# Vector-engine accumulation of the layer-2 products reworked to two running sums with one per-operation semaphore, plus a new order for the startup loads

A Trainium2 kernel in raw Bass, reviewed for correctness before it was run.

## The reference

~~~python
import numpy as np
import jax
import jax.numpy as jnp
def _softmax(x, axis=-1):
    return jax.nn.softmax(x, axis=axis)
def _gelu(x):
    return jax.nn.gelu(x, approximate=True)
def _silu(x):
    return jax.nn.silu(x)
def _sigmoid(x):
    return jax.nn.sigmoid(x)
def _layernorm(x, axis=-1, eps=1e-05):
    m = jnp.mean(x, axis=axis, keepdims=True)
    v = jnp.var(x, axis=axis, keepdims=True)
    return (x - m) / jnp.sqrt(v + eps)
def _scatter_add(tgt, idx, src, axis=0):
    return tgt.at[idx].add(src)
def _segment_sum(src, seg, n):
    return jax.ops.segment_sum(src, seg, n)
kernel_name = 'mk_rec_standalone_d1_rec_r8_0b0195'
def setup_inputs(seed: int=0):
    np.random.seed(seed)
    _w = jnp.asarray
    def _rec_inputs():
        import jax
        import jax.numpy as jnp
        _rk = jax.random.key(seed)
        r_inputs = -0.000849101 + 1.0004 * jax.random.normal(jax.random.fold_in(_rk, 1), (512, 39, 16), jnp.float32)
        return r_inputs
    r_inputs = _rec_inputs()
    def _L0_rec_setup():
        import jax, jax.numpy as jnp
        import numpy as np
        B, F0, D = (256, 39, 16)
        CROSS = [128, 128, 128]
        key = jax.random.key(seed)
        k0, k1, k2, k3 = jax.random.split(key, 4)
        inputs = jax.random.normal(k0, (B, F0, D), dtype=jnp.float32)
        f0 = jax.random.normal(k1, (F0 * F0, CROSS[0]), dtype=jnp.float32) * 0.05
        f1 = jax.random.normal(k2, (CROSS[0] * F0, CROSS[1]), dtype=jnp.float32) * 0.05
        f2 = jax.random.normal(k3, (CROSS[1] * F0, CROSS[2]), dtype=jnp.float32) * 0.05
        return {'inputs': inputs, 'f0': f0, 'f1': f1, 'f2': f2}
    _L0_rec_all = _L0_rec_setup()
    _L0_rec_in = {k: v for k, v in _L0_rec_all.items() if k in ('f0', 'f1', 'f2')}
    del _L0_rec_all
    return {'r_inputs': r_inputs, 'L0_rec_f0': _L0_rec_in['f0'], 'L0_rec_f1': _L0_rec_in['f1'], 'L0_rec_f2': _L0_rec_in['f2']}
def reference(r_inputs, L0_rec_f0, L0_rec_f1, L0_rec_f2):
    import jax
    import jax.numpy as jnp
    def _L0_rec_ref(inputs, f0, f1, f2):
        import jax, jax.numpy as jnp
        import numpy as np
        B, F0, D = (256, 39, 16)
        CROSS = [128, 128, 128]
        filters = [f0, f1, f2]
        x0 = inputs
        xk = inputs
        outs = []
        for W in filters:
            b, f, d = x0.shape
            g = xk.shape[1]
            z = jnp.einsum('bfd,bgd->bfgd', x0, xk).reshape(b, f * g, d)
            cur = jnp.einsum('bpd,pm->bmd', z, W)
            outs.append(cur)
            xk = cur
        result = jnp.concatenate(outs, axis=1)
        return jnp.sum(result, axis=-1)
    y = _L0_rec_ref(r_inputs, L0_rec_f0, L0_rec_f1, L0_rec_f2)
    return y
_drawn_inputs = setup_inputs
def setup_inputs(seed=0):
    import zlib
    import numpy as np
    out = dict(_drawn_inputs(seed))
    spreads = {}
    factors = {}
    for name, (base, spread) in spreads.items():
        noise = np.random.default_rng([zlib.crc32(name.encode()), seed]).standard_normal(out[name].shape)
        drawn = base * np.exp(spread * noise) if base else spread * noise
        out[name] = jnp.asarray(drawn.astype(out[name].dtype))
    for name, factor in factors.items():
        out[name] = (out[name] * factor).astype(out[name].dtype)
    return out
~~~

## The kernel before

This version passed the check below.

~~~python
from contextlib import ExitStack
import concourse.bass as bass
from concourse import mybir
ALU = mybir.AluOpType
ACT = mybir.ActivationFunctionType
F32 = mybir.dt.float32
F32R = mybir.dt.float32r
AX_X = mybir.AxisListType.X
B, F, D, M = 512, 39, 16, 128
N = B * D
P = 128
CHUNK = 512
CHUNKS = N // CHUNK
TILE = 128
TPC = CHUNK // TILE
BT = TILE // D
BC = CHUNK // D
SHIFTS = F // 2 + 1
SPT = P // F
ROWS = SPT * F
PT = -(-SHIFTS // SPT)
F1 = F + 1
GF = 4
FV = 16
VG = [(f, GF) for f in range(0, FV, GF)]
SG = [(f, min(GF, F - f)) for f in range(FV, F, GF)]
NV, NS = len(VG), len(SG)
NG = NV + NS
IS_V = [0, 1, 0, 1, 0, 1, 0, 1, 0, 0]
GROUPS = []
for v in IS_V:
    GROUPS.append((v, sum(1 for k, _ in GROUPS if k == v)))
V_BANK = [0, 1, 2, 0, 1, 2, 0, 1]
S_BANK = [0, 1, 2, 0, 1, 2] * 2
RING = 3
ZR = 2
Z_AFTER = [0, 1, 2, 4, 5, 6, 8]
ZH_AFTER = [1, 3, 4, 7, 9, 10, 13]
ZL_AFTER = [1, 2, 4, 5, 6, 8, 9]
L1_AFTER = [4, 5, 6, 8, 9, 10, 12]
SUM_AFTER = 2
STORE_AFTER = 3
X1_AT = 5
X1H_AFTER = (TPC - 1) * NS + 1
STEPS = 6
PROD_FREE = [None, 1, 3, 2, 5, 4]
X1L_AFTER = (TPC - 1) * NV + 1
def rows_of(t):
    return F * min(SPT, SHIFTS - SPT * t)
def uses_back(places, i):
    return next(k for k in range(1, len(places) + 1) if places[(i - k) % len(places)] == places[i])
def cin(nc, xrows, xcols, xdiag, w0, w1, w2, yt):
    with ExitStack() as ctx:
        def sb(name, shape, dt=F32):
            return ctx.enter_context(nc.sbuf_tensor(name, shape, dt))
        def ps(name):
            return ctx.enter_context(nc.psum_tensor(name, [P, 512], F32))
        def sem(name):
            return ctx.enter_context(nc.semaphore(name))
        w1h = sb("w1h", [P, F * M], F32R)
        w1l = sb("w1l", [P, F * M], F32R)
        w2s = sb("w2s", [P, F * M])
        S = sb("S", [P, F1, B])
        early = S[:, :, :].rearrange("p f b -> p (f b)")
        w1raw = early[:, 0:F * M]
        w0pair = [early[0:ROWS, F * M + i * PT * M:F * M + (i + 1) * PT * M] for i in range(2)]
        w0sym = early[0:ROWS, F * M + 2 * PT * M:F * M + 3 * PT * M]
        w0h = sb("w0h", [ROWS, PT * M], F32R)
        w0l = sb("w0l", [ROWS, PT * M], F32R)
        xshift = [sb(f"xshift{t}", [ROWS, CHUNK]) for t in range(PT)]
        xbase = [sb(f"xbase{i}", [ROWS, CHUNK]) for i in range(2)]
        zh = [sb(f"zh{i}", [ROWS, CHUNK], F32R) for i in range(ZR)]
        zl = [sb(f"zl{i}", [ROWS, CHUNK], F32R) for i in range(ZR)]
        x1h = [sb(f"x1h{i}", [P, CHUNK], F32R) for i in range(2)]
        x1l = [sb(f"x1l{i}", [P, CHUNK], F32R) for i in range(2)]
        xcol = [sb(f"xcol{i}", [P, TPC * F]) for i in range(2)]
        xd = [sb(f"xd{i}", [P, BT * F1]) for i in range(2)]
        acc = [sb(f"acc{i}", [P, GF * M]) for i in range(2)]
        acc_half = sb("acc_half", [P, GF * M // 2])
        acc_sum = sb("acc_sum", [P, M])
        prod0 = [sb(f"prod0{i}", [P, GF * M]) for i in range(2)]
        prod_rest = sb("prod_rest", [P, NS - 1, GF * M])
        q = [sb(f"q{i}", [P, M]) for i in range(2)]
        x2 = [sb(f"x2{i}", [P, M]) for i in range(2)]
        y1 = sb("y1", [P, B])
        y3 = prod0[0][:, :]
        vbank = [ps(f"vbank{i}") for i in range(RING)]
        sbank = [ps(f"sbank{i}") for i in range(RING)]
        l1bank = ps("l1bank")
        Sbank = ps("Sbank")
        w0_loaded = sem("w0_loaded")
        w1_loaded = [sem(f"w1_loaded{i}") for i in range(NG)]
        w2_loaded = sem("w2_loaded")
        xshift_loaded = [sem(f"xshift_loaded{t}") for t in range(PT)]
        xbase_loaded = [sem(f"xbase_loaded{i}") for i in range(2)]
        xcol_loaded = [sem(f"xcol_loaded{i}") for i in range(2)]
        xd_loaded = [sem(f"xd_loaded{i}") for i in range(2)]
        w0sym_ready = sem("w0sym_ready")
        w0h_ready = sem("w0h_ready")
        w0l_ready = sem("w0l_ready")
        w1h_ready = sem("w1h_ready")
        w1l_ready = sem("w1l_ready")
        z_ready = sem("z_ready")
        zh_ready = sem("zh_ready")
        zl_ready = sem("zl_ready")
        l1_steps = sem("l1_steps")
        x1h_ready = sem("x1h_ready")
        x1l_ready = sem("x1l_ready")
        l1_free = sem("l1_free")
        v_full = sem("v_full")
        v_half = sem("v_half")
        v_done = sem("v_done")
        half_ready = sem("half_ready")
        sum_ready = sem("sum_ready")
        s_full = sem("s_full")
        s_done = sem("s_done")
        pool_step = sem("pool_step")
        q_ready = sem("q_ready")
        x2_ready = sem("x2_ready")
        S_full = sem("S_full")
        S_stored = sem("S_stored")
        y3_full = sem("y3_full")
        y3_ready = sem("y3_ready")
        y_stored = sem("y_stored")
        pieces = [VG[g] if v else SG[g] for v, g in GROUPS]
        def prod(j, g):
            return prod0[j % 2][:, :] if g == 0 else prod_rest[:, g - 1, :]
        def count(ck, per_chunk, more):
            return ck[0] * per_chunk + (ck[1] * per_chunk + more)
        def window(t, at):
            return bass.AP(xrows.tensor, at, [[N, rows_of(t) // F], [N, F], [1, CHUNK]])
        block = ctx.enter_context(nc.Block())
        @block.sync
        def _(sp):
            def at_column(ck, more):
                col = count(ck, CHUNK, more)
                return col if isinstance(col, int) else sp.snap(col)
            def load_shift(t, at):
                sp.dma_start(xshift[t][0:rows_of(t), :], window(t, at)).then_inc(xshift_loaded[t], 16)
            def load_base(par, ck):
                src = bass.AP(xrows.tensor, at_column(ck, 0), [[0, SPT], [N, F], [1, CHUNK]])
                sp.dma_start(xbase[par][:, :], src).then_inc(xbase_loaded[par], 16)
            def load_cols(par, ck):
                sp.dma_start(xcol[par][:, :], xcols[:, bass.ds(count(ck, TPC * F, 0), TPC * F)]) \
                  .then_inc(xcol_loaded[par], 16)
            def load_diag(par, tile):
                sp.dma_start(xd[par][:, :], xdiag[:, bass.ds(tile, BT * F1)]).then_inc(xd_loaded[par], 16)
            sp.dma_start(w0pair[0], w0[0, :, :]).then_inc(w0_loaded, 16)
            load_base(0, (0, 0))
            for t in range(0, PT, 2):
                load_shift(t, t * SPT * N)
            for i, (f, n) in enumerate(pieces):
                if i == NG // 2:
                    load_cols(0, (0, 0))
                if i % 2 == 0:
                    sp.dma_start(w1raw[:, f * M:(f + n) * M], w1[:, f * M:(f + n) * M]).then_inc(w1_loaded[i], 16)
            load_base(1, (1, 0))
            for t in range(PT):
                sp.wait_ge(l1_steps, t + 1)
                load_shift(t, t * SPT * N + CHUNK)
            load_cols(1, (1, 0))
            load_diag(0, 0)
            load_diag(1, BT * F1)
            sp.dma_start(w2s[:, :], w2[:, :]).then_inc(w2_loaded, 16)
            def chunk(ck, par, first=False, last=False, tail=False):
                if not first and not last:
                    sp.wait_ge(x2_ready, count(ck, TPC, 0))
                    load_cols(1 - par, (ck[0], ck[1] + 1))
                for j in range(TPC):
                    if not last and not tail:
                        if j == 0:
                            load_base(par, (ck[0], ck[1] + 2))
                        for t in range(PT):
                            if ZL_AFTER[t] // NV == j:
                                at = at_column((ck[0], ck[1] + 2), t * SPT * N)
                                sp.wait_ge(zl_ready, count(ck, PT, t + 1))
                                load_shift(t, at)
                    if not (first and j < 2):
                        sp.wait_ge(S_full, count(ck, TPC, j - 1))
                        load_diag(j % 2, count(ck, TPC * BT * F1, j * BT * F1))
            chunk((0, 0), 0, first=True)
            with sp.Fori(1, CHUNKS - 4, 2) as c:
                chunk((c, 0), 1)
                chunk((c, 1), 0)
            chunk((CHUNKS - 3, 0), 1)
            chunk((CHUNKS - 2, 0), 0, tail=True)
            chunk((CHUNKS - 1, 0), 1, last=True)
            sp.wait_ge(l1_free, CHUNKS)
            sp.dma_start(yt[0:M, :], y1[:, :]).then_inc(y_stored, 16)
            sp.wait_ge(S_stored, CHUNKS * TPC)
            sp.dma_start(yt[M:2 * M, :], S[:, F, :]).then_inc(y_stored, 16)
            sp.wait_ge(y3_ready, 1)
            sp.dma_start(yt[2 * M:3 * M, :], y3).then_inc(y_stored, 16)
            sp.wait_ge(y_stored, 3 * 16)
        @block.tensor
        def _(pe):
            def layer1_plain(t):
                r = rows_of(t)
                pe.wait_ge(z_ready, t + 1)
                pe.matmul(l1bank[:, :], w0sym[0:r, t * M:(t + 1) * M], xshift[t][0:r, :],
                          start=(t == 0), stop=(t == PT - 1)).then_inc(l1_steps, 1)
            def layer1(t, ck):
                r = rows_of(t)
                wc = slice(t * M, (t + 1) * M)
                pe.wait_ge(zl_ready, count(ck, PT, t + 1 - PT))
                h, l = zh[t % ZR][0:r, :], zl[t % ZR][0:r, :]
                pe.matmul(l1bank[:, :], w0h[0:r, wc], h, start=(t == 0), stop=False)
                pe.matmul(l1bank[:, :], w0h[0:r, wc], l, start=False, stop=False)
                pe.matmul(l1bank[:, :], w0l[0:r, wc], h, start=False, stop=(t == PT - 1)).then_inc(l1_steps, 1)
            def scores(ck, par, j, i, first):
                v, g = GROUPS[i]
                if v:
                    per, bank, places, full, done, (f, n) = NV, vbank, V_BANK, v_full, v_done, VG[g]
                else:
                    per, bank, places, full, done, (f, n) = NS, sbank, S_BANK, s_full, s_done, SG[g]
                g2 = per * (j % 2) + g
                back = uses_back(places, g2)
                if not (first and per * j + g < back):
                    pe.wait_ge(done, count(ck, per * TPC, per * j + g - back + 1))
                out = bank[places[g2]][:, 0:n * M]
                cols = slice(j * TILE, (j + 1) * TILE)
                wc = slice(f * M, (f + n) * M)
                if first and j == 0:
                    pe.wait_ge(w1l_ready, i + 1)
                if i % 2 == 0:
                    pe.matmul(out, x1h[par][:, cols], w1h[:, wc], start=True, stop=False)
                    pe.matmul(out, x1h[par][:, cols], w1l[:, wc], start=False, stop=False)
                    if j == 0 and i == 0:
                        pe.wait_ge(x1l_ready, count(ck, 1, 1))
                    pe.matmul(out, x1l[par][:, cols], w1h[:, wc], start=False, stop=True).then_inc(full, 1)
                else:
                    pe.matmul(out, x1l[par][:, cols], w1h[:, wc], start=True, stop=False)
                    pe.matmul(out, x1h[par][:, cols], w1h[:, wc], start=False, stop=False)
                    pe.matmul(out, x1h[par][:, cols], w1l[:, wc], start=False, stop=True).then_inc(full, 1)
            def sum_d(ck, j, only=False):
                par = j % 2
                pe.wait_ge(x2_ready, count(ck, TPC, j + 1))
                pe.wait_ge(xd_loaded[par], count(ck, 16 * TPC // 2, 16 * (j // 2 + 1)))
                if not only:
                    pe.wait_ge(S_stored, count(ck, TPC, j))
                pe.matmul(Sbank[:, 0:BT * F1], x2[par][:, :], xd[par][:, :], start=True, stop=True).then_inc(S_full, 1)
            def layer3(b0, b1, between=None):
                for f in range(F):
                    if between and f in between:
                        sum_d((CHUNKS - 1, 0), between[f])
                    mm = pe.matmul(l1bank[:, b0:b1], w2s[:, f * M:(f + 1) * M], S[:, f, b0:b1],
                                   start=(f == 0), stop=(f == F - 1))
                mm.then_inc(y3_full, 1)
            def chunk(ck, par, first=False, last=False):
                pe.wait_ge(x1h_ready, count(ck, 1, 1))
                for j in range(TPC):
                    for i, (v, g) in enumerate(GROUPS):
                        scores(ck, par, j, i, first)
                        if i == SUM_AFTER and not (first and j < 2):
                            sum_d(ck, j - 2, only=first and j == 2)
                        for t in range(PT):
                            if not last and v and L1_AFTER[t] == NV * j + g:
                                if t == 0 and first:
                                    pe.wait_ge(w0l_ready, 1)
                                if t == 0:
                                    pe.wait_ge(l1_free, count(ck, 1, 1))
                                layer1(t, (ck[0], ck[1] + 1))
            pe.wait_ge(w0sym_ready, 1)
            for t in range(PT):
                layer1_plain(t)
            chunk((0, 0), 0, first=True)
            with pe.Fori(1, CHUNKS - 2, 2) as c:
                chunk((c, 0), 1)
                chunk((c, 1), 0)
            chunk((CHUNKS - 1, 0), 1, last=True)
            pe.wait_ge(w2_loaded, 16)
            pe.wait_ge(S_stored, CHUNKS * TPC // 2)
            layer3(0, B // 2, between={F // 2: TPC - 2, F - F // 4: TPC - 1})
            pe.wait_ge(S_stored, CHUNKS * TPC)
            layer3(B // 2, B)
        @block.scalar
        def _(act):
            def split_x1(ck, par):
                act.wait_ge(l1_steps, count(ck, PT, PT))
                act.activation(x1h[par][:, :], l1bank[:, :], ACT.Copy).then_inc(x1h_ready, 1)
            def store_S(ck, j):
                act.wait_ge(S_full, count(ck, TPC, j + 1))
                act.activation(S[:, :, bass.ds(count(ck, BC, j * BT), BT)],
                               Sbank[:, 0:BT * F1].rearrange("p (b f) -> p f b", f=F1), ACT.Copy).then_inc(S_stored, 1)
            def heads(t, ck):
                r = rows_of(t)
                act.wait_ge(z_ready, count(ck, PT, t + 1))
                act.wait_ge(l1_steps, count(ck, PT, max(t - ZR + 1, 0)))
                act.activation(zh[t % ZR][0:r, :], xshift[t][0:r, :], ACT.Copy).then_inc(zh_ready, 1)
            def chunk(ck, par, first=False, last=False):
                act.wait_ge(xcol_loaded[par], count(ck, 8, 8 if par else 16))
                for j in range(TPC):
                    for g, (f0, n) in enumerate(SG):
                        if g == 0 and not (first and j < 2):
                            act.wait_ge(q_ready, count(ck, TPC, j - 1))
                        if g > 0 and not (first and j < 1):
                            act.wait_ge(pool_step, count(ck, TPC * STEPS, (j - 1) * STEPS + PROD_FREE[g]))
                        act.wait_ge(s_full, count(ck, NS * TPC, NS * j + g + 1))
                        for i in range(n):
                            op = act.activation(prod(j, g)[:, i * M:(i + 1) * M],
                                                sbank[S_BANK[NS * (j % 2) + g]][:, i * M:(i + 1) * M], ACT.Copy,
                                                scale=xcol[par][:, j * F + f0 + i:j * F + f0 + i + 1])
                        op.then_inc(s_done, 1)
                        if g == STORE_AFTER and not (first and j < 2):
                            store_S(ck, j - 2)
                        for t in range(PT):
                            if not last and ZH_AFTER[t] == NS * j + g:
                                heads(t, (ck[0], ck[1] + 1))
                        if not last and X1H_AFTER == NS * j + g:
                            split_x1((ck[0], ck[1] + 1), 1 - par)
            act.dma_start(w0pair[1], w0[1, :, :]).then_inc(w0_loaded, 16)
            for t in range(1, PT, 2):
                act.dma_start(xshift[t][0:rows_of(t), :], window(t, t * SPT * N)).then_inc(xshift_loaded[t], 16)
            for i, (f, n) in enumerate(pieces):
                if i % 2 == 1:
                    act.dma_start(w1raw[:, f * M:(f + n) * M], w1[:, f * M:(f + n) * M]).then_inc(w1_loaded[i], 16)
            for i, (f, n) in enumerate(pieces):
                act.wait_ge(w1_loaded[i], 16)
                act.activation(w1h[:, f * M:(f + n) * M], w1raw[:, f * M:(f + n) * M], ACT.Copy).then_inc(w1h_ready, 1)
                if i == X1_AT:
                    split_x1((0, 0), 0)
            act.wait_ge(w0sym_ready, 1)
            act.activation(w0h[:, :], w0sym, ACT.Copy).then_inc(w0h_ready, 1)
            chunk((0, 0), 0, first=True)
            with act.Fori(1, CHUNKS - 2, 2) as c:
                chunk((c, 0), 1)
                chunk((c, 1), 0)
            chunk((CHUNKS - 1, 0), 1, last=True)
            for j in range(TPC - 2, TPC):
                store_S((CHUNKS - 1, 0), j)
            act.wait_ge(y3_full, 2)
            act.activation(y3, l1bank[:, :], ACT.Copy).then_inc(y3_ready, 1)
        @block.vector
        def _(dve):
            def products(t, ck, par):
                r = rows_of(t)
                if t == 0:
                    dve.wait_ge(xbase_loaded[par], count(ck, 8, 8 if par else 16))
                dve.wait_ge(xshift_loaded[t], count(ck, 16, 16))
                dve.tensor_tensor(xshift[t][0:r, :], xbase[par][0:r, :], xshift[t][0:r, :], ALU.mult).then_inc(z_ready, 1)
            def rests(t, ck):
                r = rows_of(t)
                dve.wait_ge(zh_ready, count(ck, PT, t + 1 - PT))
                dve.tensor_tensor(zl[t % ZR][0:r, :], xshift[t][0:r, :], zh[t % ZR][0:r, :].bitcast(F32), ALU.subtract) \
                   .then_inc(zl_ready, 1)
            def split_x1(ck, par):
                dve.wait_ge(x1h_ready, count(ck, 1, 1))
                dve.tensor_tensor(x1l[par][:, :], l1bank[:, :], x1h[par][:, :].bitcast(F32), ALU.subtract) \
                   .then_inc(x1l_ready, 1)
                dve.tensor_reduce(y1[:, bass.ds(count(ck, BC, 0), BC)],
                                  l1bank[:, :].rearrange("p (b d) -> p b d", d=D), AX_X, ALU.add).then_inc(l1_free, 1)
            def fold(ck, j):
                H = GF * M // 2
                a = acc[j % 2]
                dve.wait_ge(v_done, count(ck, NV * TPC, NV * (j + 1)))
                dve.tensor_tensor(acc_half[:, :], a[:, 0:H], a[:, H:2 * H], ALU.add).then_inc(half_ready, 1)
            def fold_again(ck, j):
                dve.wait_ge(half_ready, count(ck, TPC, j + 1))
                dve.tensor_tensor(acc_sum[:, :], acc_half[:, 0:M], acc_half[:, M:2 * M], ALU.add).then_inc(sum_ready, 1)
            def finish_x2(ck, j, early=False):
                i = j % 2
                dve.wait_ge(sum_ready, count(ck, TPC, j + 1))
                dve.wait_ge(q_ready, count(ck, TPC, j + 1))
                if not early:
                    dve.wait_ge(S_full, count(ck, TPC, j - 1))
                dve.tensor_tensor(x2[i][:, :], acc_sum[:, :], q[i][:, :], ALU.add).then_inc(x2_ready, 1)
            def scale_and_sum(ck, par, j, g):
                f0, n = VG[g]
                bank = vbank[V_BANK[NV * (j % 2) + g]]
                dve.wait_ge(v_full, count(ck, NV * TPC, NV * j + g + 1))
                for i in range(n):
                    a = acc[j % 2][:, i * M:(i + 1) * M]
                    x = xcol[par][:, j * F + f0 + i:j * F + f0 + i + 1]
                    src = bank[:, i * M:(i + 1) * M]
                    if g == 0:
                        op = dve.tensor_scalar(a, src, x, None, ALU.mult)
                    else:
                        if i == 0:
                            dve.wait_ge(v_half, count(ck, NV * TPC, NV * j + g))
                        if i == n // 2:
                            dve.wait_ge(v_done, count(ck, NV * TPC, NV * j + g))
                        op = dve.scalar_tensor_tensor(a, src, x, a, ALU.mult, ALU.add)
                    if i == n // 2 - 1:
                        op.then_inc(v_half, 1)
                op.then_inc(v_done, 1)
            def chunk(ck, par, first=False, last=False):
                dve.wait_ge(xcol_loaded[par], count(ck, 8, 8 if par else 16))
                for j in range(TPC):
                    for g in range(NV):
                        scale_and_sum(ck, par, j, g)
                        if not (first and j == 0):
                            if g == 0:
                                fold(ck, j - 1)
                            if g == 1:
                                fold_again(ck, j - 1)
                            if g == 2:
                                finish_x2(ck, j - 1, early=first and j < 3)
                        for t in range(PT):
                            if not last and ZL_AFTER[t] == NV * j + g:
                                rests(t, (ck[0], ck[1] + 1))
                            if not last and Z_AFTER[t] == NV * j + g:
                                products(t, (ck[0], ck[1] + 1), 1 - par)
                        if not last and X1L_AFTER == NV * j + g:
                            split_x1((ck[0], ck[1] + 1), 1 - par)
            dve.wait_ge(w0_loaded, 32)
            dve.tensor_tensor(w0sym, w0pair[0], w0pair[1], ALU.add).then_inc(w0sym_ready, 1)
            for t in range(PT):
                products(t, (0, 0), 0)
            for i, (f, n) in enumerate(pieces):
                wc = slice(f * M, (f + n) * M)
                dve.wait_ge(w1h_ready, i + 1)
                dve.tensor_tensor(w1l[:, wc], w1raw[:, wc], w1h[:, wc].bitcast(F32), ALU.subtract).then_inc(w1l_ready, 1)
                if i == X1_AT:
                    split_x1((0, 0), 0)
            dve.wait_ge(w0h_ready, 1)
            dve.tensor_tensor(w0l[:, :], w0sym, w0h[:, :].bitcast(F32), ALU.subtract).then_inc(w0l_ready, 1)
            chunk((0, 0), 0, first=True)
            with dve.Fori(1, CHUNKS - 2, 2) as c:
                chunk((c, 0), 1)
                chunk((c, 1), 0)
            chunk((CHUNKS - 1, 0), 1, last=True)
            fold((CHUNKS - 1, 0), TPC - 1)
            fold_again((CHUNKS - 1, 0), TPC - 1)
            finish_x2((CHUNKS - 1, 0), TPC - 1)
        @block.gpsimd
        def _(pool):
            def sum_products(ck, j, early=False):
                n = SG[-1][1] * M
                p = [prod(j, g) for g in range(NS)]
                H = GF * M // 2
                def wait_groups(k):
                    pool.wait_ge(s_done, count(ck, NS * TPC, NS * j + k))
                def add(out, a, b, after=None):
                    if after:
                        pool.wait_ge(pool_step, count(ck, TPC * STEPS, STEPS * j + after))
                    return pool.tensor_tensor(out, a, b, ALU.add)
                wait_groups(2)
                add(p[0], p[0], p[1]).then_inc(pool_step, 1)
                wait_groups(4)
                add(p[2], p[2], p[3]).then_inc(pool_step, 1)
                add(p[0], p[0], p[2], after=2).then_inc(pool_step, 1)
                wait_groups(6)
                add(p[4][:, 0:n], p[4][:, 0:n], p[5][:, 0:n]).then_inc(pool_step, 1)
                add(p[0], p[0], p[4], after=4).then_inc(pool_step, 1)
                add(p[0][:, 0:H], p[0][:, 0:H], p[0][:, H:2 * H], after=5).then_inc(pool_step, 1)
                if not early:
                    pool.wait_ge(x2_ready, count(ck, TPC, j - 1))
                pool.wait_ge(pool_step, count(ck, TPC * STEPS, STEPS * j + 6))
                add(q[j % 2][:, :], p[0][:, 0:M], p[0][:, M:2 * M]).then_inc(q_ready, 1)
            for j in range(TPC):
                sum_products((0, 0), j, early=j < 2)
            with pool.Fori(1, CHUNKS) as c:
                for j in range(TPC):
                    sum_products((c, 0), j)
_INS = ["xrows", "xcols", "xdiag", "w0", "w1", "w2"]
def kernel(r_inputs, L0_rec_f0, L0_rec_f1, L0_rec_f2):
    import numpy as np
    import concourse.bacc as bacc
    from concourse import mybir as mb
    from concourse.bass_utils import run_bass_kernel_spmd
    x = np.asarray(r_inputs)
    f0 = np.asarray(L0_rec_f0).reshape(F, F, M)
    rows = x.transpose(1, 0, 2).reshape(F, N)
    xrows = np.concatenate([rows, rows[:SHIFTS]], axis=0)
    tiles = x.transpose(0, 2, 1).reshape(N // TILE, TILE, F)
    xcols = tiles.transpose(1, 0, 2).reshape(TILE, -1)
    diag = np.zeros((TILE, N // TILE, BT, F1), x.dtype)
    for b in range(BT):
        diag[b * D:(b + 1) * D, :, b, :F] = tiles[:, b * D:(b + 1) * D, :].transpose(1, 0, 2)
        diag[b * D:(b + 1) * D, :, b, F] = 1
    w0 = np.zeros((2, PT * SPT, F, M), f0.dtype)
    fs = np.arange(F)
    for s in range(SHIFTS):
        w0[0, s] = f0[fs, (fs + s) % F]
        if s:
            w0[1, s] = f0[(fs + s) % F, fs]
    w0 = w0.reshape(2, PT, ROWS, M).transpose(0, 2, 1, 3).reshape(2, ROWS, PT * M)
    w1, w2 = (np.asarray(w).reshape(F, M, M).transpose(1, 0, 2).reshape(M, F * M) for w in (L0_rec_f1, L0_rec_f2))
    arrays = {n: np.ascontiguousarray(a) for n, a in zip(_INS, (xrows, xcols, diag.reshape(TILE, -1), w0, w1, w2))}
    nc = bacc.Bacc("TRN2", target_bir_lowering=False, num_devices=1)
    args = [nc.dram_tensor(n, a.shape, mb.dt.from_np(a.dtype), kind="ExternalInput").ap() for n, a in arrays.items()]
    yt = nc.dram_tensor("yt", (3 * M, B), mb.dt.float32, kind="ExternalOutput").ap()
    cin(nc, *args, yt)
    r = run_bass_kernel_spmd(nc, [arrays], core_ids=[0])
    return np.ascontiguousarray(r.results[0]["yt"].T)
~~~

## The change

The layer-2 sum over the first 16 fields kept four partial sums per tile and needed two folding adds. This version keeps two, one for even and one for odd fields, so one add finishes the sum and `finish_x2` can run one group earlier. A single semaphore `v_step`, raised once per scale-and-accumulate, replaces `v_half`, `v_done` and `half_ready`, and it also tells TensorE when a PSUM bank is free. At startup the first base and shift rows are loaded ahead of the layer-1 weights, so the first product does not wait for `w0pair`.

~~~diff
--- before.py
+++ after.py
@@ -74,10 +74,9 @@
         x1h = [sb(f"x1h{i}", [P, CHUNK], F32R) for i in range(2)]
         x1l = [sb(f"x1l{i}", [P, CHUNK], F32R) for i in range(2)]
         xcol = [sb(f"xcol{i}", [P, TPC * F]) for i in range(2)]
         xd = [sb(f"xd{i}", [P, BT * F1]) for i in range(2)]
-        acc = [sb(f"acc{i}", [P, GF * M]) for i in range(2)]
-        acc_half = sb("acc_half", [P, GF * M // 2])
+        acc = [sb(f"acc{i}", [P, 2 * M]) for i in range(2)]
         acc_sum = sb("acc_sum", [P, M])
         prod0 = [sb(f"prod0{i}", [P, GF * M]) for i in range(2)]
         prod_rest = sb("prod_rest", [P, NS - 1, GF * M])
         q = [sb(f"q{i}", [P, M]) for i in range(2)]
@@ -107,11 +106,9 @@
         x1h_ready = sem("x1h_ready")
         x1l_ready = sem("x1l_ready")
         l1_free = sem("l1_free")
         v_full = sem("v_full")
-        v_half = sem("v_half")
-        v_done = sem("v_done")
-        half_ready = sem("half_ready")
+        v_step = sem("v_step")
         sum_ready = sem("sum_ready")
         s_full = sem("s_full")
         s_done = sem("s_done")
         pool_step = sem("pool_step")
@@ -144,11 +141,11 @@
                 sp.dma_start(xcol[par][:, :], xcols[:, bass.ds(count(ck, TPC * F, 0), TPC * F)]) \
                   .then_inc(xcol_loaded[par], 16)
             def load_diag(par, tile):
                 sp.dma_start(xd[par][:, :], xdiag[:, bass.ds(tile, BT * F1)]).then_inc(xd_loaded[par], 16)
+            load_base(0, (0, 0))
             sp.dma_start(w0pair[0], w0[0, :, :]).then_inc(w0_loaded, 16)
-            load_base(0, (0, 0))
-            for t in range(0, PT, 2):
+            for t in range(2, PT, 2):
                 load_shift(t, t * SPT * N)
             for i, (f, n) in enumerate(pieces):
                 if i == NG // 2:
                     load_cols(0, (0, 0))
@@ -209,15 +206,19 @@
                 pe.matmul(l1bank[:, :], w0l[0:r, wc], h, start=False, stop=(t == PT - 1)).then_inc(l1_steps, 1)
             def scores(ck, par, j, i, first):
                 v, g = GROUPS[i]
                 if v:
-                    per, bank, places, full, done, (f, n) = NV, vbank, V_BANK, v_full, v_done, VG[g]
+                    per, bank, places, full, (f, n) = NV, vbank, V_BANK, v_full, VG[g]
                 else:
-                    per, bank, places, full, done, (f, n) = NS, sbank, S_BANK, s_full, s_done, SG[g]
+                    per, bank, places, full, (f, n) = NS, sbank, S_BANK, s_full, SG[g]
                 g2 = per * (j % 2) + g
                 back = uses_back(places, g2)
                 if not (first and per * j + g < back):
-                    pe.wait_ge(done, count(ck, per * TPC, per * j + g - back + 1))
+                    past = per * j + g - back + 1
+                    if v:
+                        pe.wait_ge(v_step, count(ck, FV * TPC, GF * past))
+                    else:
+                        pe.wait_ge(s_done, count(ck, NS * TPC, past))
                 out = bank[places[g2]][:, 0:n * M]
                 cols = slice(j * TILE, (j + 1) * TILE)
                 wc = slice(f * M, (f + n) * M)
                 if first and j == 0:
@@ -307,11 +308,12 @@
                             if not last and ZH_AFTER[t] == NS * j + g:
                                 heads(t, (ck[0], ck[1] + 1))
                         if not last and X1H_AFTER == NS * j + g:
                             split_x1((ck[0], ck[1] + 1), 1 - par)
-            act.dma_start(w0pair[1], w0[1, :, :]).then_inc(w0_loaded, 16)
-            for t in range(1, PT, 2):
+            for t in (0, *range(1, PT, 2)):
                 act.dma_start(xshift[t][0:rows_of(t), :], window(t, t * SPT * N)).then_inc(xshift_loaded[t], 16)
+                if t == 0:
+                    act.dma_start(w0pair[1], w0[1, :, :]).then_inc(w0_loaded, 16)
             for i, (f, n) in enumerate(pieces):
                 if i % 2 == 1:
                     act.dma_start(w1raw[:, f * M:(f + n) * M], w1[:, f * M:(f + n) * M]).then_inc(w1_loaded[i], 16)
             for i, (f, n) in enumerate(pieces):
@@ -349,15 +351,11 @@
                    .then_inc(x1l_ready, 1)
                 dve.tensor_reduce(y1[:, bass.ds(count(ck, BC, 0), BC)],
                                   l1bank[:, :].rearrange("p (b d) -> p b d", d=D), AX_X, ALU.add).then_inc(l1_free, 1)
             def fold(ck, j):
-                H = GF * M // 2
                 a = acc[j % 2]
-                dve.wait_ge(v_done, count(ck, NV * TPC, NV * (j + 1)))
-                dve.tensor_tensor(acc_half[:, :], a[:, 0:H], a[:, H:2 * H], ALU.add).then_inc(half_ready, 1)
-            def fold_again(ck, j):
-                dve.wait_ge(half_ready, count(ck, TPC, j + 1))
-                dve.tensor_tensor(acc_sum[:, :], acc_half[:, 0:M], acc_half[:, M:2 * M], ALU.add).then_inc(sum_ready, 1)
+                dve.wait_ge(v_step, count(ck, FV * TPC, FV * (j + 1)))
+                dve.tensor_tensor(acc_sum[:, :], a[:, 0:M], a[:, M:2 * M], ALU.add).then_inc(sum_ready, 1)
             def finish_x2(ck, j, early=False):
                 i = j % 2
                 dve.wait_ge(sum_ready, count(ck, TPC, j + 1))
                 dve.wait_ge(q_ready, count(ck, TPC, j + 1))
@@ -368,22 +366,17 @@
                 f0, n = VG[g]
                 bank = vbank[V_BANK[NV * (j % 2) + g]]
                 dve.wait_ge(v_full, count(ck, NV * TPC, NV * j + g + 1))
                 for i in range(n):
-                    a = acc[j % 2][:, i * M:(i + 1) * M]
-                    x = xcol[par][:, j * F + f0 + i:j * F + f0 + i + 1]
+                    f = f0 + i
+                    a = acc[j % 2][:, f % 2 * M:(f % 2 + 1) * M]
+                    x = xcol[par][:, j * F + f:j * F + f + 1]
                     src = bank[:, i * M:(i + 1) * M]
-                    if g == 0:
-                        op = dve.tensor_scalar(a, src, x, None, ALU.mult)
+                    if f < 2:
+                        dve.tensor_scalar(a, src, x, None, ALU.mult).then_inc(v_step, 1)
                     else:
-                        if i == 0:
-                            dve.wait_ge(v_half, count(ck, NV * TPC, NV * j + g))
-                        if i == n // 2:
-                            dve.wait_ge(v_done, count(ck, NV * TPC, NV * j + g))
-                        op = dve.scalar_tensor_tensor(a, src, x, a, ALU.mult, ALU.add)
-                    if i == n // 2 - 1:
-                        op.then_inc(v_half, 1)
-                op.then_inc(v_done, 1)
+                        dve.wait_ge(v_step, count(ck, FV * TPC, FV * j + f - 1))
+                        dve.scalar_tensor_tensor(a, src, x, a, ALU.mult, ALU.add).then_inc(v_step, 1)
             def chunk(ck, par, first=False, last=False):
                 dve.wait_ge(xcol_loaded[par], count(ck, 8, 8 if par else 16))
                 for j in range(TPC):
                     for g in range(NV):
@@ -391,22 +384,21 @@
                         if not (first and j == 0):
                             if g == 0:
                                 fold(ck, j - 1)
                             if g == 1:
-                                fold_again(ck, j - 1)
-                            if g == 2:
                                 finish_x2(ck, j - 1, early=first and j < 3)
                         for t in range(PT):
                             if not last and ZL_AFTER[t] == NV * j + g:
                                 rests(t, (ck[0], ck[1] + 1))
                             if not last and Z_AFTER[t] == NV * j + g:
                                 products(t, (ck[0], ck[1] + 1), 1 - par)
                         if not last and X1L_AFTER == NV * j + g:
                             split_x1((ck[0], ck[1] + 1), 1 - par)
-            dve.wait_ge(w0_loaded, 32)
-            dve.tensor_tensor(w0sym, w0pair[0], w0pair[1], ALU.add).then_inc(w0sym_ready, 1)
             for t in range(PT):
                 products(t, (0, 0), 0)
+                if t == 0:
+                    dve.wait_ge(w0_loaded, 32)
+                    dve.tensor_tensor(w0sym, w0pair[0], w0pair[1], ALU.add).then_inc(w0sym_ready, 1)
             for i, (f, n) in enumerate(pieces):
                 wc = slice(f * M, (f + n) * M)
                 dve.wait_ge(w1h_ready, i + 1)
                 dve.tensor_tensor(w1l[:, wc], w1raw[:, wc], w1h[:, wc].bitcast(F32), ALU.subtract).then_inc(w1l_ready, 1)
@@ -419,9 +411,8 @@
                 chunk((c, 0), 1)
                 chunk((c, 1), 0)
             chunk((CHUNKS - 1, 0), 1, last=True)
             fold((CHUNKS - 1, 0), TPC - 1)
-            fold_again((CHUNKS - 1, 0), TPC - 1)
             finish_x2((CHUNKS - 1, 0), TPC - 1)
         @block.gpsimd
         def _(pool):
             def sum_products(ck, j, early=False):
~~~

## The check

The check is the build for the chip, then a run in the instruction-level simulator with its race detector on. The run must end, and the outputs must be finite and agree with the reference within bounds. The ways it can end:

A. it passes
B. a data race: two accesses to the same memory (SBUF, PSUM or DRAM) that nothing orders, a PSUM bank conflict among them
C. a semaphore race: a wait that different increments can meet, or an increment or clear that is not ordered with a wait and can change what the wait sees
D. deadlock or hang: instructions wait on each other for ever, whether the build finds the cycle, the simulator stops, or the run times out
E. NaN or inf turns up in an output or on the way
F. wrong values: finite, but they differ from the reference by more than the check allows
G. a read of memory that was never written or still holds another tile's data, or an access out of bounds
H. the build refuses the kernel: no space, an operand or instruction that the hardware rules do not allow, or a check of the builder such as low-precision accumulation
I. the chip stops the program with an error

## The review, before the run

**`v_step` counts.** Each tile raises it 16 times (`FV`), so each chunk raises it 64 times, matching `count(ck, FV * TPC, ...)`. Only VectorE increments it.

Operation `f >= 2` waits for `FV * j + f - 1`, which means operations 0 to f-2 of the tile are complete. Its accumulator was last written by f-2, so the read-after-write is covered with one operation in flight. The old code already let a later VectorE increment vouch for an earlier operation: `v_half` was raised only on `i == 1` but guarded `i == 0` as well. This is the same in-order reasoning.

**vbank reuse.** TensorE waits for `GF * past`. In the first chunk, group 3 has `back` 3, so it waits for 4, which is all of group 0. Tile 1 group 0 (bank 1, `back` 3) waits for 8, which is groups 0 and 1. This equals the old `v_done` condition times four. The final value is 1024; `xd_loaded` already reached 512.

**acc.** Fields 0 and 1 overwrite with `tensor_scalar`, so nothing unwritten is read. Tile j reuses the buffer of tile j-2. That tile's `fold` read it in tile j-1, and `finish_x2` then waited on `sum_ready`, so the read is complete. In `fold(ck, -1)`, `-1 % 2` selects `acc[1]`, which tile 3 of the previous chunk wrote.

**acc_sum.** This deserves the least trust, because `fold` now writes it one group earlier. Write to read is ordered by `sum_ready`. For read to next write, `finish_x2(j)` issues after group 1 of tile j+1. `fold(j+1)` waits for `FV * (j + 2)`, which includes the eight later operations of groups 2 and 3. Their in-order completion covers the read.

**Earlier `finish_x2`, deadlock.** VectorE now stops after group 1 of tile j for GpSimd's `q` of tile j-1. That needs all six ScalarE groups of tile j-1.

- ScalarE can stall there in `heads`. `heads(2)` follows S4 of tile 0 and needs `l1_steps` from `layer1(0)`, which TensorE issues after V0 of tile 1.
- `layer1(0)` needs `rests(0)` from VectorE tile 0 group 1, and V0 of tile 1 needs only tile-0 vector groups. TensorE issues both before V1 of tile 1, so VectorE's wait can be met.
- `heads(5)` follows S4 of tile 1 and needs `layer1(3)` after V0 of tile 2. That needs `rests(3)` in tile 1 group 1, just after `finish_x2(0)`, which depends only on ScalarE's tile 0.
- `heads(3)` and `heads(6)` need `products` at group 0, before the new stop.
- The `S_full` wait inside `finish_x2(j-1)` needs `sum_d(j-3)`, issued in the previous tile. No cycle found.

**x2, q, xcol, xbase.** `x2` reuse is still gated by `S_full` and `q` reuse by `x2_ready`. From chunk 1 on, SyncE's reload of `xcol` and `xbase` waits for `x2_ready`. That still follows every VectorE operation of the previous chunk through `sum_ready`, and every ScalarE group through `q_ready`.

**Startup.** Shifts 0, 1, 3, 5 load from ScalarE's queue and 2, 4, 6 from SyncE's, so each loads once. The first reload of `xshift[0]` waits for `l1_steps`, which follows VectorE's wait for the first load. `w0_loaded` still needs 32 from two DMAs. `w0sym` is now added after `products(0)`. TensorE waits for both `w0sym_ready` and `z_ready`, and neither load depends on a later step.

**Shapes and names.** `acc` is 256 columns and `f % 2` picks a half. The `xcol` column `j * F + f` is the same one as before. No use of `v_done`, `v_half`, `half_ready`, `acc_half` or `fold_again` remains. SBUF use shrinks.

**Numerics.** The fp32 sum over 16 fields is only reassociated. The matmul splits are untouched.

**Build.** VectorE gains register-valued waits in the loop body (112 on `v_step` in the accumulate step over two chunks). ScalarE already carries over a hundred of the same form.

Chances: A 93%, B 2%, C 1%, D 1%, E 0.5%, F 1%, G 0.5%, H 1%, I 0%.

Forecast: A.

## The result

The version passed the check.

## Why

**Running sums.** Field f adds into the half that field f-2 wrote. The order comes from `dve.wait_ge(v_step, count(ck, FV * TPC, FV * j + f - 1))`. With one increment per operation, f - 1 increments of the tile mean fields 0 to f-2 are complete, so one operation may still be in flight and it uses the other half. A bound of `f - 2` would leave field f-2's write unordered with the read. The Trainium skill's VectorE page says the engine's pipeline flush does not make a same-engine read-after-write safe. It also reports that a semaphore or one intervening operation removed the stale reads it measured, so what a chip would do with that looser bound is not shown.

**Totals.** Each tile raises `v_step` 16 times and each chunk 64, which equals `FV * TPC`. Over 16 chunks the total is 1024. No path skips an increment: both `tensor_scalar` and `scalar_tensor_tensor` carry `.then_inc(v_step, 1)`.

**PSUM banks.** TensorE used to count groups and now counts operations, so the threshold is scaled: `pe.wait_ge(v_step, count(ck, FV * TPC, GF * past))`. Group 3 of the first tile reuses bank 0 and waits for 4, the last read of group 0. An unscaled `past` would wait for 1, with three reads of that bank still to come. In the first tile of a loop trip, group 0 has `back` 2 and `past` -1. The wait is then 64c - 4, which covers group 2 of the preceding tile 3, the last user of bank 0.

**acc and acc_sum.** Tile j restarts `acc[j % 2]` with no wait of its own. `finish_x2` of tile j-2, run in tile j-1, has already waited on `sum_ready`, so the fold's read is over. `acc_sum` is read after group 1 of tile j+1 and next written after group 0 of tile j+2. The writer's wait, `FV * (j + 1)` in the fold's own numbering, includes the eight operations of groups 2 and 3 that follow the read. The old kernel relied on a later VectorE increment in the same way, and it passed.

**Earlier finish.** VectorE now waits for q of tile j-1 before group 2 of tile j. ScalarE can be held up in tile j-1 by `heads`. One close case is `heads(5)` in tile 1, which needs `layer1(3)` after V0 of tile 2. That layer needs `rests(3)`, placed in VectorE's tile 1 group 1, ahead of `finish_x2` of tile 1 in code order.

Had `rests(3)` and the rests after it stood at tile 2 group 1 or later, they would follow that `finish_x2` in the code. VectorE would wait there for q, and q would wait through GpSimd, ScalarE and TensorE for `rests(3)`: a cycle (worked out, not run). `heads(4)` needs `products(4)`, which follows `finish_x2` of tile 0. Of ScalarE's work that finish needs nothing past tile 0, so it is safe too.

**Startup.** ScalarE's queue loads shifts 0, 1, 3 and 5 and SyncE's loads 2, 4 and 6. Keeping `range(0, PT, 2)` on SyncE would have loaded `xshift[0]` twice on one semaphore. TensorE waits for `w0sym_ready` and then `z_ready`, so moving the `w0sym` add behind the first product costs no ordering.

**Overlay.** `S` shares bytes with `w1raw`, `w0pair` and `w0sym`. The first `store_S` needs `S_full`, hence `x2_ready`, hence VectorE operations issued after the last `w0l` read. TensorE's own reads come earlier in its stream and through `l1_steps`, and ScalarE's are covered through VectorE's waits on `w1h_ready` and `w0h_ready`, which come before those operations.

**Not settled.** One pass shows neither a gain in speed nor the error margin left. The broken variants above were not run.

## On a chip

The new code raises a semaphore on every accumulate, 16 per tile where `v_half` and `v_done` together gave 8, and the Trainium skill's VectorE page warns of a trn2 bug in which dense semaphore increments from one engine can deadlock another. Whether this rate comes near that limit is not shown. The orderings that count a later VectorE increment as proof of an earlier one also rest here on the simulator's accepting them, with no chip run shown.

## The review in hindsight

The forecast was right. The deciding steps were the exact reading of "operations 0 to f-2 of the tile are complete", the check that the bank thresholds equal "the old `v_done` condition times four", and the walk through `heads` for the earlier finish.

Three places were left open, all harmless. The deadlock list gives `heads(2)`, `heads(3)`, `heads(5)` and `heads(6)`, yet `products(1)` and `products(4)`, needed by `heads(1)` and `heads(4)`, now come after the moved `finish_x2` in the same group. The code closes it, because that finish asks ScalarE for nothing past the previous tile. ScalarE's `split_x1` in tile 3 is not listed either: it needs `layer1(6)` and so `rests(6)`, which now follows the moved `finish_x2` in tile 2 group 1, a tile earlier.

The review also does not mention that `S` lies over `w1raw`, `w0pair` and `w0sym`. The change moves the chain leading to the first `store_S` forward by one group, so the overlay deserved a line.

## What to carry to other kernels

When several semaphores are merged into one with a finer count, rescale every waiter, including those on other engines, and check the first trip and the negative offsets at a loop's start with numbers. When an operation that waits on another engine is moved earlier, list what now follows it in its own stream and ask whether the awaited engine needs any of it. A running sum kept on one VectorE still needs a semaphore wait or an explicit drain between the write and the next read of each accumulator, and alternating two accumulators lets such a wait lag by one operation, provided the count is raised in the order of the operations.
